# A change to a kernel

A Trainium2 kernel in raw Bass. Each change is traced through the code before it is run; then its result is given, and at the end why.

## The inputs

From the reference program:

~~~python
kernel_name = 'mk_gnn_preln_d1_gnn_r8_5a63aa'
_drawn_inputs = setup_inputs
def setup_inputs(seed: int=0):
    np.random.seed(seed)
    _w = jnp.asarray
    def _rec_inputs():
        import jax
        import jax.numpy as jnp
        _gk = jax.random.key(seed)
        x = -0.000202 + 1 * jax.random.normal(jax.random.fold_in(_gk, 1), (6250, 128), jnp.float32)
        src = jax.random.randint(jax.random.fold_in(_gk, 2), (100000,), 0, 6250, jnp.int32)
        dst = jax.random.randint(jax.random.fold_in(_gk, 3), (100000,), 0, 6250, jnp.int32)
        _o = jnp.argsort(dst, stable=True)
        src = src[_o]
        dst = dst[_o]
        edge_attr_128 = -8.16379e-05 + 0.999858 * jax.random.normal(jax.random.fold_in(_gk, 12), (100000, 128), jnp.float32)
        return (x, src, dst, edge_attr_128)
    x, src, dst, edge_attr_128 = _rec_inputs()
    def _L0_gnn_setup():
        import jax, jax.numpy as jnp
        import numpy as np
        N_NODES = 6250
        N_EDGES = 100000
        D = 128
        RRELU_SLOPE = (1.0 / 8.0 + 1.0 / 3.0) / 2.0
        def _layer(h, edge_feats, src, dst, deg, iso, Wn, Ws, Wi, num_nodes):
            msg = (h[src] + edge_feats) @ Wn.T
            agg = jax.ops.segment_sum(msg, dst, num_segments=num_nodes)
            agg = agg / jnp.maximum(deg, 1.0)[:, None]
            self_msg = jnp.where(iso[:, None], h @ Wi.T, h @ Ws.T)
            x = agg + self_msg
            return jnp.where(x >= 0, x, RRELU_SLOPE * x)
        key = jax.random.key(seed)
        ks = jax.random.split(key, 10)
        s = 1.0 / np.sqrt(D)
        return {'node_feats': jax.random.normal(ks[0], (N_NODES, D), dtype=jnp.float32), 'edge_feats': jax.random.normal(ks[1], (N_EDGES, D), dtype=jnp.float32), 'src': jax.random.randint(ks[2], (N_EDGES,), 0, N_NODES, dtype=jnp.int32), 'dst': jax.random.randint(ks[3], (N_EDGES,), 0, N_NODES, dtype=jnp.int32), 'Wn0': jax.random.uniform(ks[4], (D, D), jnp.float32, -s, s), 'Ws0': jax.random.uniform(ks[5], (D, D), jnp.float32, -s, s), 'Wi0': jax.random.uniform(ks[6], (D, D), jnp.float32, -s, s), 'Wn1': jax.random.uniform(ks[7], (D, D), jnp.float32, -s, s), 'Ws1': jax.random.uniform(ks[8], (D, D), jnp.float32, -s, s), 'Wi1': jax.random.uniform(ks[9], (D, D), jnp.float32, -s, s)}
    _L0_gnn_all = _L0_gnn_setup()
    _L0_gnn_in = {k: v for k, v in _L0_gnn_all.items() if k in ('Wn0', 'Ws0', 'Wi0', 'Wn1', 'Ws1', 'Wi1')}
    del _L0_gnn_all
    return {'x': x, 'src': src, 'dst': dst, 'edge_attr_128': edge_attr_128, 'L0_gnn_Wn0': _L0_gnn_in['Wn0'], 'L0_gnn_Ws0': _L0_gnn_in['Ws0'], 'L0_gnn_Wi0': _L0_gnn_in['Wi0'], 'L0_gnn_Wn1': _L0_gnn_in['Wn1'], 'L0_gnn_Ws1': _L0_gnn_in['Ws1'], 'L0_gnn_Wi1': _L0_gnn_in['Wi1']}
def setup_inputs(seed=0):
    import zlib
    import numpy as np
    out = dict(_drawn_inputs(seed))
    spreads = {}
    factors = {}
    for name, (base, spread) in spreads.items():
        noise = np.random.default_rng([zlib.crc32(name.encode()), seed]).standard_normal(out[name].shape)
        drawn = base * np.exp(spread * noise) if base else spread * noise
        out[name] = jnp.asarray(drawn.astype(out[name].dtype))
    for name, factor in factors.items():
        out[name] = (out[name] * factor).astype(out[name].dtype)
    return out
~~~

## The kernel

This version passes the check below. Parts that the changes do not touch are left out, as marked.

~~~python
import concourse.bass as bass
from concourse import mybir
from contextlib import ExitStack
def gnn_program(nc, x, src, dst, edge_attr, Wn0, Ws0, Wi0, Wn1, Ws1, Wi1, out):
    fp32 = mybir.dt.float32
    bf16 = mybir.dt.bfloat16
    i32 = mybir.dt.int32
    i16 = mybir.dt.int16
    ALU = mybir.AluOpType
    ACT = mybir.ActivationFunctionType
    AX = mybir.AxisListType
    ds = bass.ds
# ... lines 13 to 19 stand in the diff
    WINDOWS = -(-COLS // W)
    TABLE = WINDOWS * W
    TAIL_N = NODES - (BLOCKS - 1) * BLOCK
    NB = 5
    STEPS = BLOCKS // NB
    TILES = 2 * BLOCKS
    UNITS = 16
    CHUNKS = 14
    UNIT = P * CHUNKS
    SPAN = 4
    ALL_CHUNKS = UNITS * CHUNKS
    HALF = ALL_CHUNKS // 2
    CW = 14
    CODES = TILES * CW
    COUNTED = UNITS * UNIT
    SLOTS = 16
    QUADS = 4
    QS = SLOTS // QUADS
    GROUP = P * SLOTS
    FULL = (EDGES - COUNTED) // GROUP
    GROUPS = FULL + 1
    TAIL_P = (EDGES - COUNTED - FULL * GROUP) // SLOTS
# ... lines 42 to 44 left out
    BUILT0 = ALL_CHUNKS
    BUILT = ROUNDS * SLOTS
# ... lines 47 to 53 left out
    assert COUNTED + FULL * GROUP + TAIL_P * SLOTS == EDGES and 0 < TAIL_P <= P
    assert GROUPS == 3 + 4 * ROUNDS and FIRST_B + 2 * ROUNDS - 2 == BLOCKS - 3 and AT_END[4] == AT_END[3] + 1
    assert UNITS // 2 * CHUNKS == HALF and BLOCKS % NB == 0 and TAIL_N % 2 == 0
    G0, G1 = COUNTED, COUNTED + FULL * GROUP
    edge_full = edge_attr[G0:G1, :].rearrange("(g p k) d -> p g (k d)", p=P, k=SLOTS)
    edge_tail = edge_attr[G1:EDGES, :].rearrange("(p k) d -> p (k d)", k=SLOTS)
    edge_unit = edge_attr[0:COUNTED, :].rearrange("(u p k) d -> p u (k d)", p=P, k=CHUNKS)
    x_full = x[0:(BLOCKS - 1) * BLOCK, :].rearrange("(b p j) d -> p b (j d)", p=P, j=2)
    x_tail = x[(BLOCKS - 1) * BLOCK:NODES, :].rearrange("(p j) d -> p (j d)", j=2)
    out_full = out[0:(BLOCKS - 1) * BLOCK, :].rearrange("(b p j) d -> p b (j d)", p=P, j=2)
    out_tail = out[(BLOCKS - 1) * BLOCK:NODES, :].rearrange("(p j) d -> p (j d)", j=2)
    ctx = ExitStack()
    with ctx:
        def sb(name, shape, dt=fp32):
            return ctx.enter_context(nc.sbuf_tensor(name, shape, dt))
        def pb(name, shape):
            return ctx.enter_context(nc.psum_tensor(name, shape, fp32))
        def sem(name):
# ... lines 72 to 78 stand in the diff
        gath = sb("gath", [P, SLOTS, D])
        edge = sb("edge", [P, SLOTS, D])
        hot = sb("hot", [P, SLOTS, W])
        src_sb = sb("src_sb", [P, GROUPS, SLOTS], i32)
        dst_sb = sb("dst_sb", [P, GROUPS, SLOTS])
        idx = sb("idx", [P, SLOTS], i32)
        iota = sb("iota", [P, W])
        ones = sb("ones", [P, P])
# ... lines 87 to 101 stand in the diff
        iota_lane = sb("iota_lane", [P, P], bf16)
        iota_code = sb("iota_code", [P, CODES], i16)
        lane_hot = sb("lane_hot", [P, 2, P], bf16)
        code_hot = sb("code_hot", [P, 2, CODES], bf16)
        base_i = sb("base_i", [1, GROUPS + UNITS], i32)
        mixed_i = sb("mixed_i", [1, 1], i32)
        row_in = sb("row_in", [P, 2, D])
        mean = sb("mean", [P, BLOCK])
        h_lone = sb("h_lone", [P, BLOCK])
        h_met = sb("h_met", [P, BLOCK])
        made = sb("made", [P, BLOCK])
# ... lines 113 to 115 left out
        in_u_hot = u_hot[:, :, :].rearrange("p k w -> p (k w)")
        in_u_edge = u_edge[:, 2:CHUNKS, :].rearrange("p k d -> p (k d)")
        def nth(buffer, i, count=1):
            return buffer[:, i * BLOCK:(i + count) * BLOCK]
# ... lines 120 to 123 left out
        with ExitStack() as setup:
            def setup_sb(name, shape, dt=fp32):
                return setup.enter_context(nc.sbuf_tensor(name, shape, dt))
            dst_i = setup_sb("dst_i", [P, GROUPS, SLOTS], i32)
            w_raw = setup_sb("w_raw", [P, 6, D])
            u_dst_i = setup_sb("u_dst_i", [P, UNITS, CHUNKS], i32)
# ... lines 130 to 136 left out
            c_row = setup_sb("c_row", [1, 2, ALL_CHUNKS])
            c_bad = setup_sb("c_bad", [1, 4, ALL_CHUNKS])
# ... lines 139 to 145 left out
            b_row = setup_sb("b_row", [1, 2, BUILT])
            b_bad = setup_sb("b_bad", [1, 4, BUILT])
# ... lines 148 to 162 left out
        h_parts = sb("h_parts", [P, 3, TILES, D], bf16)
# ... lines 164 to 168 left out
        p_unit = pb("p_unit", [P, 512])
        p_prod = pb("p_prod", [P, 512])
# ... lines 171 to 213 left out
        s_added = sem("s_added")
        u_rows = sem("u_rows")
        u_hots = sem("u_hots")
        u_win = sem("u_win")
        u_win_added = sem("u_win_added")
        u_lane = sem("u_lane")
        u_code = sem("u_code")
        u_gap = sem("u_gap")
# ... lines 222 to 227 stand in the diff
        u_prod_added = sem("u_prod_added")
        x_idx = sem("x_idx")
        x_gath = [sem(f"x_gath{kind}") for kind in range(2)]
        x_edge = [sem(f"x_edge{kind}") for kind in range(2)]
        x_moved = sem("x_moved")
        x_hot = sem("x_hot")
        x_win = sem("x_win")
        x_added = sem("x_added")
# ... lines 236 to 249 left out
        def general(engine):
            engine.wait_ge(s_base, 1)
            return engine.value_load(mixed_i[0:1, 0:1], min_val=0, max_val=1)
        def blocks_of(j, first):
            if first == 0:
                return [(FIRST_B, 0, 2)]
            if first is not None and first < LAG:
# ... lines 257 to 284 left out
        def _(sp):
# ... lines 286 to 311 left out
            def load_edges(q, g, n):
                at = slice(q * QS * D, (q + 1) * QS * D)
                to = edge[:, q * QS:(q + 1) * QS, :].rearrange("p k d -> p (k d)")
                sp.wait_ge(s_used, QUADS * n + (q + 1))
                if g is None:
                    sp.dma_start(to[0:TAIL_P, :], edge_tail[:, at]).then_inc(s_edge[q], 16)
                else:
                    sp.dma_start(to, edge_full[:, ds(g, 1), at].rearrange("p g n -> p (g n)")).then_inc(s_edge[q], 16)
            def store_block(layer, b, i, last=False):
# ... lines 321 to 328 left out
                else:
                    sp.dma_start(h_rows[1][:, ds(b, 1), :].rearrange("p b n -> p (b n)"),
                                 x_sb[:, ds(b, 1), :].rearrange("p b n -> p (b n)")).then_inc(n_store, 16)
                if layer:
                    sp.wait_ge(n_store, 16 * m + 16)
            def unit_rows(u):
                sp.wait_ge(u_win, u + 1)
                sp.dma_start(u_edge[:, :, :].rearrange("p k d -> p (k d)"),
                             edge_unit[:, ds(u, 1), :].rearrange("p u n -> p (u n)")).then_inc(u_rows, 16)
            def counts_of(half):
                return count[:, half, :, :].rearrange("p t w -> p (t w)")
            def store_counts(u, half):
                sp.wait_ge(u_cnt_added, CHUNKS * u + (CHUNKS + 1))
# ... lines 342 to 348 left out
            def end_loads(layer):
# ... lines 350 to 354 left out
                if layer:
                    for i in range(len(AT_END)):
                        to = end_x[:, 2 * i:2 * i + 2, :].rearrange("p k d -> p (k d)")
                        if AT_END[i] == BLOCKS - 1:
                            sp.dma_start(to[0:TAIL_N // 2, :], x_tail).then_inc(n_end_rows, 16)
                        else:
                            sp.dma_start(to, x_full[:, AT_END[i], :]).then_inc(n_end_rows, 16)
# ... lines 362 to 438 left out
            with sp.If(mixed_sp != 0):
# ... lines 440 to 446 left out
                with sp.Fori(0, FULL) as g:
                    sp.wait_ge(x_win, g * (WINDOWS - 1) + 1)
                    sp.dma_start(whole, edge_full[:, ds(g, 1), :].rearrange("p g n -> p (g n)")).then_inc(x_edge[0], 16)
# ... lines 450 to 465 left out
        def _(pool):
# ... lines 467 to 483 left out
            pool.affine_select(out=ident[:, :], in_=ident[:, :], compare_op=ALU.not_equal, fill=1.0,
                               base=0, pattern=[[-1, P]], channel_multiplier=1).then_inc(s_ident, 1)
# ... lines 486 to 489 left out
            pool.memset(count[:, 0, :, :], 0.0).then_inc(s_zeroed, 1)
# ... lines 491 to 505 left out
            for layer in range(2):
# ... lines 507 to 515 left out
                with pool.If(mixed_pool != 0):
                    for kind, (items, slots, _) in enumerate(KINDS):
                        with pool.Fori(0, items) as g:
                            pool.wait_ge(x_idx, g + (layer * (GROUPS + UNITS) + kind * GROUPS + 1))
# ... lines 520 to 523 left out
        def _(act):
# ... lines 525 to 542 left out
            for c in range(STEPS):
# ... lines 544 to 546 left out
                for t in range(2 * NB * c, 2 * NB * (c + 1)):
                    row = x_sb[:, t // 2, (t % 2) * D:(t % 2 + 1) * D]
                    ins = act.activation(row, row, ACT.Relu, bias=shift[:, t:t + 1], scale=rstd[:, t:t + 1])
                ins.then_inc(s_norm, 1)
# ... lines 551 to 555 left out
            def product_out(m, node=p_node, to=made[:, :]):
                act.wait_ge(n_prod, m + 1)
                act.activation(to, node, ACT.Copy).then_inc(n_made, 1)
            def part_of_h(layer, part, c):
                if part:
                    act.wait_ge(s_rest[part - 1], layer * STEPS + c + 1)
                act.activation(h_parts[:, part, 2 * NB * c:2 * NB * (c + 1), :].rearrange("p t d -> p (t d)"),
                               x_sb[:, NB * c:NB * (c + 1), :].rearrange("p b n -> p (b n)"),
                               ACT.Copy).then_inc(s_part[part], 1)
            def code_hots(c, half):
                act.wait_ge(u_cnt, c + 1)
                act.activation(code_hot[:, half, :], iota_code[:, :], ACT.Abs, bias=code[:, ds(c, 1)]).then_inc(u_gap, 1)
# ... lines 568 to 598 left out
            for layer in range(2):
# ... lines 600 to 639 left out
                with act.If(mixed_act != 0):
# ... lines 641 to 644 left out
                    for kind, (items, slots, w0) in enumerate(KINDS):
                        table = (src_sb, u_src)[kind]
                        with act.Fori(0, items) as g:
                            act.wait_ge(x_win, g * (WINDOWS - w0) + (x_start(layer, kind) + 1))
# ... lines 649 to 653 left out
        def _(dve):
            chain = [0]
            def link(ins):
                chain[0] += 1
                ins.then_inc(s_chain, 1)
                dve.wait_ge(s_chain, chain[0])
# ... lines 660 to 664 left out
            def moments(c):
                dve.wait_ge(s_x[c], 32 if c == STEPS - 1 else 16)
                for t in range(2 * NB * c, 2 * NB * (c + 1)):
                    ins = dve.bn_stats(stats[:, t, :], x_sb[:, t // 2, (t % 2) * D:(t % 2 + 1) * D])
                link(ins)
                for t in range(2 * NB * c, 2 * NB * (c + 1)):
                    ins = dve.bn_aggr(mv[:, t, :], stats[:, t, :])
                ins.then_inc(s_mv, 1)
# ... lines 673 to 683 left out
            link(dve.tensor_reduce(ends_part[:, 1, :], dst_sb[:, :, :], AX.X, ALU.max))
            link(dve.tensor_scalar(dst_sb[:, FULL, :], dst_sb[:, FULL, :], 0.0, float(2 * TABLE), ALU.is_lt, ALU.mult))
            link(dve.tensor_tensor(dst_sb[:, FULL, :], dst_sb[:, FULL, :], dst_i[:, FULL, :], ALU.add))
            dve.tensor_reduce(ends_part[:, 0, :], dst_sb[:, :, :], AX.X, ALU.min).then_inc(s_ends_part, 1)
            dve.wait_ge(s_chk, 32)
            link(dve.tensor_copy(u_dst[:, :, :], u_dst_i[:, :, :]))
            built = [t[:, :].unsqueeze(1) for t in (b_src, b_dst, b_tmp, b_tile, b_lane_f, b_code_f)]
            counted = [t[:, :, :] for t in (c_src, c_dst, c_tmp, c_tile, c_lane_f, c_code_f)]
            dve.wait_ge(s_chk_b, 2 * 16 * ROUNDS)
            for (_, c_d, _, _, _, code_f), least, most in ((counted, c_ends[:, 0, :], c_ends[:, 1, :]),
                                                          (built, b_ends[:, 0:1], b_ends[:, 1:2])):
                link(dve.tensor_copy(code_f, c_d))
                link(dve.tensor_reduce(least, code_f, AX.X, ALU.min))
                dve.tensor_reduce(most, code_f, AX.X, ALU.max).then_inc(s_chk_part, 1)
            for (c_s, _, tmp, tile, lane_f, code_f), least in ((counted, c_ends[:, 0, :]), (built, b_ends[:, 0:1])):
                rows_, parts_ = c_s.shape[0], c_s.shape[1]
                link(dve.tensor_scalar(tmp, c_s, 1, 127, ALU.arith_shift_right, ALU.bitwise_and))
                dve.tensor_copy(lane_f, tmp)
                link(dve.tensor_scalar(tile, c_s, 8, 1, ALU.arith_shift_right, ALU.logical_shift_left))
                link(dve.tensor_scalar(tmp, c_s, 1, None, ALU.bitwise_and))
                dve.tensor_tensor(code_f, least.unsqueeze(2).broadcast_to([rows_, parts_, P]), code_f, ALU.subtract)
                link(dve.tensor_tensor(tile, tile, tmp, ALU.add))
                dve.scalar_tensor_tensor(code_f, tile, float(-CW), code_f, ALU.mult, ALU.add).then_inc(s_chk_part, 1)
# ... lines 707 to 709 left out
            dve.wait_ge(s_ends, 1)
            link(dve.tensor_copy(ends[:, :, :], p_blk[0:1, 0:2 * GROUPS].rearrange("o (i g) -> o i g", i=2)))
            dve.wait_ge(s_chk_row, 1)
            link(dve.tensor_copy(c_row[:, :, :], p_unit[0:1, 0:2 * ALL_CHUNKS].rearrange("o (i c) -> o i c", i=2)))
            link(dve.tensor_copy(b_row[:, :, :], p_main[0:1, 0, 0:2 * BUILT].rearrange("o (i c) -> o i c", i=2)))
            dve.wait_ge(s_iota, 1)
            least, most = c_row[:, 0, :], c_row[:, 1, :]
            unit_least = least.rearrange("o (u c) -> o u c", c=CHUNKS)[:, :, 0:1]
# ... lines 718 to 724 stand in the diff
                dve.scalar_tensor_tensor(bad[:, 0, :], hi, float(1 - CW), lo, ALU.add, ALU.subtract)
                dve.scalar_tensor_tensor(bad[:, 1, :], lo, 1.0, hi, ALU.add, ALU.subtract)
                if each == CHUNKS:
                    link(dve.tensor_tensor(bad[:, 2, 1:], hi[:, 0:ALL_CHUNKS - 1], lo[:, 1:], ALU.subtract))
                    link(dve.tensor_copy(bad[:, 2, 0:1], bad[:, 0, 0:1]))
                else:
                    link(dve.tensor_tensor(items(bad[:, 2, :])[:, :, 1:], items(hi)[:, :, 0:each - 1], items(lo)[:, :, 1:],
                                           ALU.subtract))
                    link(dve.tensor_copy(items(bad[:, 2, :])[:, :, 0:1], items(bad[:, 0, :])[:, :, 0:1]))
# ... lines 734 to 740 stand in the diff
            dve.tensor_reduce(worst[:, 1:2], c_bad[:, :, :].rearrange("o i c -> o (i c)"), AX.X, ALU.max)
            dve.tensor_reduce(worst[:, 4:5], b_bad[:, :, :].rearrange("o i c -> o (i c)"), AX.X, ALU.max)
            dve.tensor_reduce(worst[:, 2:3], bound[:, GROUPS:GROUPS + UNITS], AX.X, ALU.max)
            link(dve.tensor_scalar(worst[:, 3:4], most[:, ALL_CHUNKS - 1:ALL_CHUNKS], float(1 - FIRST_B * BLOCK), None,
                                   ALU.add))
            link(dve.tensor_reduce(mixed[:, 0:1], worst[:, 0:5], AX.X, ALU.max))
            link(dve.tensor_scalar(mixed[:, 0:1], mixed[:, 0:1], 0.5, None, ALU.is_gt))
            link(dve.tensor_scalar(mixed[:, 1:2], mixed[:, 0:1], -1.0, 1.0, ALU.mult, ALU.add))
            link(dve.tensor_copy(bases[:, 0:GROUPS], ends[:, 0, :]))
            link(dve.tensor_scalar(bases[:, :], bases[:, :], float(TABLE - W), mixed[:, 1:2], ALU.min, ALU.mult))
            dve.tensor_copy(base_i[:, :], bases[:, :]).then_inc(s_bases, 1)
            dve.tensor_copy(mixed_i[:, :], mixed[:, 0:1]).then_inc(s_base, 1)
            dve.wait_ge(s_bases_t, 1)
            link(dve.tensor_copy(base_all[:, :], p_prod[:, 0:GROUPS + UNITS]))
            dve.tensor_tensor(dst_sb[:, :, :], dst_sb[:, :, :],
                              base_all[:, 0:GROUPS].unsqueeze(2).broadcast_to([P, GROUPS, SLOTS]), ALU.subtract)
            link(dve.tensor_tensor(u_dst[:, :, :], u_dst[:, :, :],
                                   base_all[:, GROUPS:GROUPS + UNITS].unsqueeze(2).broadcast_to([P, UNITS, CHUNKS]),
# ... lines 759 to 769 stand in the diff
                dve.tensor_tensor(into, into, p_main[:, 0, 0:W] if layer else p_main[:, :, 0:W],
                                  ALU.add).then_inc(s_done, 1)
            def base_of(g):
                return dve.value_load(base_i[0:1, ds(g, 1)], min_val=0, max_val=TABLE - W)
            def add_group(layer, g, n):
# ... lines 775 to 783 stand in the diff
                    if after:
                        after(q)
            def lane_hots(c, half):
# ... lines 787 to 808 stand in the diff
                    if s == 0 and not first:
                        add_unit_windows(u - 1)
                    add_counts(CHUNKS * u + 2 * s, count[:, half, :, :], 0)
                    one_hots(u_hot, u_dst, slice(2 * s, 2 * s + 2), u, u_hots)
                    add_counts(CHUNKS * u + (2 * s + 1), count[:, half, :, :], 1)
                if s == 5 and not first:
                    add_product(0, u + (GROUPS - 1), u - 1)
                if s >= 5 and not last:
# ... lines 817 to 819 left out
                    third = slice((s - 5) * TILES // 3, (s - 4) * TILES // 3)
                    dve.memset(count[:, 1 - half, third, :], 0.0).then_inc(u_zero, 1)
            def own_parts(layer, b, own, lone, met):
                rdeg = sums[:, 2, ds(b * BLOCK, BLOCK)].rearrange("f (p j) -> f p j", j=2)
                for to, op in ((lone, ALU.is_gt), (met, ALU.is_lt)):
                    ins = dve.scalar_tensor_tensor(to.rearrange("f (p j) -> f p j", j=2), rdeg, 1.5,
                                                   own.rearrange("f j p -> f p j"), op, ALU.mult)
                ins.then_inc(n_parts, 1)
            def mean_of(to, cols, total):
                return dve.scalar_tensor_tensor(to, sums[:, 2, cols], 1.0, total, ALU.min, ALU.mult)
            def parts(layer, b, i):
                m = i + layer * BLOCKS
                cols = ds(b * BLOCK, BLOCK)
                if layer:
                    mean_of(mean[:, :], cols, sums[:, 1, cols])
                else:
                    at = 3 * m + chain[0]
                    dve.tensor_scalar(sums[:, 2, cols], sums[:, 2, cols], 0.5, None, ALU.max).then_inc(s_chain, 1)
                    dve.tensor_tensor(mean[:, :], sums[:, 0, cols], sums[:, 1, cols], ALU.add).then_inc(s_chain, 1)
                    dve.wait_ge(s_chain, at + 2)
                    mark(dve)
                    dve.reciprocal(sums[:, 2, cols], sums[:, 2, cols]).then_inc(s_chain, 1)
# ... lines 842 to 849 left out
            def rows(layer, b, i):
                dve.wait_ge(n_out, i + (layer * BLOCKS + 1))
                if layer:
                    dve.tensor_tensor(y_rows[:, :, :], p_out, x_in[:, :, :], ALU.add).then_inc(n_rows, 1)
# ... lines 854 to 860 left out
            def end_rdegs():
                for batch in range(2):
                    cols = end_cols(batch)
                    dve.tensor_scalar(sums[:, 2, cols], sums[:, 2, cols], 0.5, None, ALU.max).then_inc(n_wide, 1)
                for batch in range(2):
                    cols = end_cols(batch)
                    dve.wait_ge(n_wide, batch + 1)
                    dve.reciprocal(sums[:, 2, cols], sums[:, 2, cols]).then_inc(n_wide, 1)
            def end_means(layer, batch):
# ... lines 870 to 874 left out
                else:
                    dve.tensor_tensor(means, sums[:, 0, cols], sums[:, 1, cols], ALU.add).then_inc(n_wide, 1)
# ... lines 877 to 881 left out
            def end_rows_out(layer, i):
                dve.wait_ge(n_out, layer * BLOCKS + IN_ROUNDS + i + 1)
                if layer:
                    to = end_x[:, 2 * i:2 * i + 2, :]
                    dve.tensor_tensor(to, end_in[i], to, ALU.add).then_inc(n_rows, 1)
# ... lines 887 to 889 left out
            def end_blocks(layer):
                def act_on(i):
                    leaky(layer, IN_ROUNDS + i, end_made[i])
                dve.wait_ge(s_added, sum(GATHERED[:layer + 1]) + 1)
# ... lines 894 to 901 left out
                dve.wait_ge(u_prod_added, PRODUCTS[layer] + 1)
# ... lines 903 to 910 left out
            def weights_out():
                for i in range(2):
                    dve.wait_ge(s_wt, i + 1)
                    dve.tensor_copy(wT[:, 3 * i:3 * i + 3, :],
                                    p_cnt[:, i, 0:3 * D].rearrange("p (n d) -> p n d", n=3)).then_inc(s_wc, 1)
            def codes_out():
                dve.wait_ge(s_chk_t, 1)
                dve.tensor_copy(lane[:, 0:BUILT0 + BUILT], p_cnt[:, 0, 0:BUILT0 + BUILT])
                link(dve.tensor_copy(code[:, 0:BUILT0 + BUILT], p_cnt[:, 1, 0:BUILT0 + BUILT]))
                dve.sem_inc(s_chk_out, 1)
            def rest_of_h(layer, part, c):
                dve.wait_ge(s_part[part], layer * STEPS + c + 1)
                piece = x_sb[:, NB * c:NB * (c + 1), :].rearrange("p b n -> p (b n)")
                dve.tensor_tensor(piece, piece, h_parts[:, part, 2 * NB * c:2 * NB * (c + 1), :].rearrange(
                    "p t d -> p (t d)"), ALU.subtract).then_inc(s_rest[part], 1)
            def round_(layer, j, first=None):
# ... lines 927 to 929 left out
                for gi in range(4):
                    n = 4 * j + (3 + gi)
                    def after(q, gi=gi):
                        if not layer and (gi or first != 0):
                            u = 2 * j + (gi - 1) // 2
                            unit_step(u, (gi - 1) % 2 * 4 + q, (gi - 1) // 2 % 2, first=(first == 0 and gi in (1, 2)))
                        if gi - 1 in at_group and q == 1:
                            leaky(layer, at_group[gi - 1][1])
                        if gi - 1 in at_group and q == 2:
                            rows(layer, *at_group[gi - 1])
                    group(layer, n, n + n0, after=after)
                    if gi in at_group:
                        dve.wait_ge(s_added, n + (n0 + 1))
                        parts(layer, *at_group[gi])
            def add_built(c):
                for h in range(2):
                    add_counts(c + h, count_b, h)
            def round_1(j, first=None, last=False):
# ... lines 948 to 957 stand in the diff
                        if pos - 1 in blocks and q == 2:
                            rows(1, *blocks[pos - 1])
                        if q == 3:
# ... lines 961 to 974 stand in the diff
                n0 = layer * GROUPS
                if not layer:
                    codes_out()
                    weights_out()
                group(layer, 0, n0, first=True)
                if not layer:
                    mixed_dve = general(dve)
                chained = chain[0]
                with dve.If(mixed_dve == 0):
                    if not layer:
                        for part in range(2):
                            for c in range(STEPS):
                                rest_of_h(0, part, c)
                        dve.wait_ge(s_part[2], STEPS)
                        for h in range(2):
                            lane_hots(h, h)
                        dve.memset(sums[:, 0, 0:COLS], 0.0).then_inc(u_zero, 1)
# ... lines 992 to 998 stand in the diff
                                c = QUADS * (g - 1) + q - part
# ... lines 1000 to 1005 stand in the diff
                        rounds_1(dve, round_1)
                        leaky(1, IN_ROUNDS - 1)
                        rows(1, ROUNDS - 1 - LAG, IN_ROUNDS - 1)
                    else:
                        for j in range(LAG):
                            round_(0, j, first=j)
                        with dve.Fori(LAG, ROUNDS) as j:
                            round_(0, j)
# ... lines 1014 to 1018 left out
                with dve.If(mixed_dve != 0):
                    if not layer:
                        dve.wait_ge(s_h0, 16 * STEPS)
                        dve.memset(sums[:, 0, 0:COLS], 0.0).then_inc(u_zero, 1)
                        dve.wait_ge(u_zero, 1)
                    with dve.Fori(1, GROUPS) as g:
                        group(layer, g, g + n0)
                    add_group(layer, GROUPS - 1, n0 + GROUPS - 1)
                    dve.wait_ge(s_added, n0 + GROUPS + 1)
                    for kind, (items, slots, w0) in enumerate(KINDS):
                        table = (dst_sb, u_dst)[kind]
                        moves = x_start(layer, kind) + layer * (GROUPS + 2 * UNITS) + kind * GROUPS
                        per_item = WINDOWS - w0 + 1 + kind
                        with dve.Fori(0, items) as g:
                            here = table[:, ds(g, 1), :].rearrange("p g k -> p (g k)")
                            if kind:
                                dve.tensor_scalar(here, here, float(W), None, ALU.add).then_inc(x_moved, 1)
                                dve.wait_ge(x_moved, g * per_item + (moves + 1))
                                mark(dve)
                            with dve.Fori(0, WINDOWS - w0) as w:
                                m = g * (WINDOWS - w0) + w + x_start(layer, kind)
                                dve.tensor_scalar(here, here, float(-W), None, ALU.add).then_inc(x_moved, 1)
                                dve.wait_ge(x_moved, g * per_item + w + (moves + kind + 1))
# ... lines 1042 to 1045 left out
                            dve.tensor_scalar(here, here, float((WINDOWS - 1) * W), None, ALU.add).then_inc(x_moved, 1)
# ... lines 1047 to 1053 left out
        def _(pe):
# ... lines 1055 to 1063 left out
            for i in range(2):
# ... lines 1065 to 1067 left out
                ins = nc.tensor.transpose(p_main[0:1, 0, i * BUILT:(i + 1) * BUILT], b_ends[:, i:i + 1], ident[:, :])
            ins.then_inc(s_chk_row, 1)
            pe.wait_ge(s_ends_out, 2)
            for i in range(2):
                ins = nc.tensor.transpose(p_blk[0:1, i * GROUPS:(i + 1) * GROUPS], ends_group[:, i:i + 1],
                                          ident[0:GROUPS, 0:GROUPS])
            ins.then_inc(s_ends, 1)
            pe.wait_ge(s_chk_part, 4)
            for i, (table, b_table) in enumerate(((c_lane_f, b_lane_f), (c_code_f, b_code_f))):
                for h in range(2):
                    nc.tensor.transpose(p_cnt[:, i, h * HALF:(h + 1) * HALF], table[:, h, :], ident[0:HALF, 0:HALF])
                ins = nc.tensor.transpose(p_cnt[:, i, BUILT0:BUILT0 + BUILT], b_table[:, :], ident[:, :])
            ins.then_inc(s_chk_t, 1)
            pe.wait_ge(s_bases, 1)
            nc.tensor.matmul(p_prod[:, 0:GROUPS + UNITS], ones[0:1, :], bases[:, :], start=True,
                             stop=True).then_inc(s_bases_t, 1)
            def turn_weights():
                pe.wait_ge(s_w, 16 * 6)
                pe.wait_ge(s_chk_out, 1)
                for i in range(2):
                    for n in range(3):
                        ins = nc.tensor.transpose(p_cnt[:, i, n * D:(n + 1) * D], w_raw[:, 3 * i + n, :], ident[:, :])
                    ins.then_inc(s_wt, 1)
            def ones_of(hots, k):
                return hots[:, k, :].bitcast(bf16).rearrange("p (w t) -> p w t", t=2)[:, :, 1]
            def slot(layer, k, slots=SLOTS):
                begin, end = k == 0, k == slots - 1
                ins = nc.tensor.matmul(p_main[:, 0, 0:W], gath[:, k, :], hot[:, k, :], start=begin, stop=end)
                if not layer:
                    nc.tensor.matmul(p_main[:, 2, 0:W], ones_b[:, :], ones_of(hot, k), start=begin, stop=end)
                    ins = nc.tensor.matmul(p_main[:, 1, 0:W], edge[:, k, :], hot[:, k, :], start=begin, stop=end)
                return ins
            def group(layer, n, after=None):
                pe.wait_ge(s_added, n + 1)
                for q in range(QUADS):
                    pe.wait_ge(s_hot, QUADS * n + (q + 1))
                    pe.wait_ge(s_gath[q], 16 * QS * n + 16 * QS)
                    if not layer:
                        pe.wait_ge(s_edge[q], 16 * n + 16)
                    for k in range(q * QS, (q + 1) * QS):
                        ins = slot(layer, k)
                    ins.then_inc(s_used, 1)
                    if after:
                        after(q)
            def product(v, counts, t0, t1, ready=None):
                if t0 == 0:
                    pe.wait_ge(u_prod_added, v + 1)
                    pe.wait_ge(*ready)
# ... lines 1116 to 1122 stand in the diff
            def unit_product(u, half, s):
                product(u, count[:, half, :, :], TILES * s // 5, TILES * (s + 1) // 5,
                        (u_cnt_added, CHUNKS * u + (CHUNKS + 1)))
            def chunk(c, h):
                pe.wait_ge(u_lane, c + 1)
                pe.wait_ge(u_code, c + 1)
                pe.wait_ge(u_cnt_added, c + 1)
                for i in range(2):
                    ins = nc.tensor.matmul(p_cnt[:, i, 0:CODES // 2], lane_hot[:, h, :],
                                           code_hot[:, h, i * (CODES // 2):(i + 1) * (CODES // 2)],
                                           start=True, stop=True)
                ins.then_inc(u_cnt, 1)
            UNIT_EDGES = {5: range(0, 7), 6: range(7, 12), 7: range(12, CHUNKS)}
            def unit_step(u, s, half, first=False):
                if s < 7:
                    chunk(CHUNKS * u + 2 * s, 0)
                if s < 5 and not first:
                    unit_product(u - 1, 1 - half, s)
                if s == 5:
                    pe.wait_ge(u_rows, 16 * u + 16)
                    pe.wait_ge(u_win_added, u + 1)
# ... lines 1144 to 1156 stand in the diff
                loads = 16 * (layer + 1)
                pe.wait_ge(n_row_in[layer], loads * i + loads)
                turn(row_in, p_in)
            def turn(rows, to):
                for j in range(2):
                    ins = nc.tensor.transpose(to[:, j, :], rows[:, j, :], ident[:, :])
                ins.then_inc(n_in, 1)
            def products(layer, i, node=p_node, mean=mean, h_met=h_met, h_lone=h_lone):
                pe.wait_ge(n_parts, i + (layer * BLOCKS + 1))
                for n, part in enumerate((mean, h_met, h_lone)):
                    ins = nc.tensor.matmul(node, wT[:, 3 * layer + n, :], part[:, :], start=(n == 0), stop=(n == 2))
                ins.then_inc(n_prod, 1)
            def turn_out(layer, i, buffer=made, to=p_out):
                pe.wait_ge(n_act, i + (layer * BLOCKS + 1))
                pairs = buffer[:, :].rearrange("f (p j) -> f p j", j=2)
                for j in range(2):
                    ins = nc.tensor.transpose(to[:, j, :], pairs[:, :, j], ident[:, :])
                ins.then_inc(n_out, 1)
            def end_blocks(layer):
# ... lines 1176 to 1189 left out
                pe.wait_ge(u_prod_added, PRODUCTS[layer] + 1)
# ... lines 1191 to 1200 left out
            def round_(layer, j, first=None):
                n0 = layer * GROUPS
                at_group = {g: i for _, i, g in blocks_of(j, first)}
                for gi in range(4):
                    if gi in at_group:
                        turn_in(layer, at_group[gi])
                    def after(q, gi=gi):
                        s = gi % 2 * 4 + q
                        if gi in at_group and q == 1:
                            products(layer, at_group[gi])
                        if gi in at_group and q == 2:
                            turn_out(layer, at_group[gi])
                        u = 2 * j + gi // 2
                        unit_step(u, s, gi // 2, first=(first == 0 and gi < 2))
                    group(layer, 4 * j + (n0 + 3 + gi), after=after)
            def round_1(j, first=None, last=False):
                blocks = blocks_1(j, first)
                for pos in range(3):
                    n = 3 * j + (GROUPS + 3 + pos)
                    counts = (count_b, count[:, 0, :, :], count[:, 1, :, :])[pos]
# ... lines 1221 to 1224 left out
                    def after(q, pos=pos, counts=counts, ready=ready):
                        if pos in blocks and q == 1:
                            products(1, blocks[pos][1])
                        if pos in blocks and q == 2:
                            turn_out(1, blocks[pos][1])
                        build = pos > 0 and not last
                        c = SLOTS * j + (BUILT0 + SLOTS + 8 * (pos - 1) + 2 * q)
                        if build:
                            chunk(c, 0)
                        product(3 * j + (UNITS + pos), counts, TILES * q // 4, TILES * (q + 1) // 4, ready)
                        if build:
                            chunk(c + 1, 1)
                    group(1, n, after=after)
            mixed_pe = None
            for layer in range(2):
# ... lines 1240 to 1263 left out
                with pe.If(mixed_pe != 0):
                    with pe.Fori(1, GROUPS) as g:
                        group(layer, g + n0)
                    for kind, (items, slots, w0) in enumerate(KINDS):
                        with pe.Fori(0, items) as g:
                            pe.wait_ge(x_gath[kind], 16 * slots * g + 16 * slots * (items * layer + 1))
                            if not layer:
                                pe.wait_ge(x_edge[kind], 16 * g + 16)
                            mark(pe)
                            with pe.Fori(0, WINDOWS - w0) as w:
# ... lines 1274 to 1276 left out
                                for k in range(slots):
                                    ins = slot(layer, k, slots)
                                ins.then_inc(x_win, 1)
# ... lines 1280 to 1298 left out
~~~

## The check

Each version is built for the chip and then run in the instruction-level simulator with its race detector on. The run must end, and the outputs must be finite and agree with the reference within bounds. A version can fail by a data race, a semaphore race, a deadlock, NaN or inf, wrong values, a read of memory that it has not written, or a refusal by the build. The simulator fills memory that was never written with NaN and refuses most reads of bytes that still belong to an earlier tile.

## Change 1, to the kernel above

~~~diff
--- before.py
+++ after.py
@@ -13,7 +13,8 @@
     P = 128
     NODES, D = x.shape
     EDGES = src.shape[0]
-    W = 140
+    W = 144
+    WU = 128
     BLOCK = 256
     BLOCKS = -(-NODES // BLOCK)
     COLS = BLOCKS * BLOCK
@@ -72,7 +73,7 @@
             return ctx.enter_context(nc.semaphore(name))
         h_dram = [nc.dram_tensor(f"h{layer}_rows", (COLS, D), fp32, kind="Internal").ap() for layer in range(2)]
         h_rows = [h.rearrange("(b p j) d -> p b (j d)", p=P, j=2) for h in h_dram]
-        count_dram = nc.dram_tensor("count_units", (UNITS, P, TILES * W), bf16, kind="Internal").ap()
+        count_dram = nc.dram_tensor("count_units", (UNITS, P, TILES * WU), bf16, kind="Internal").ap()
         count_units = count_dram.rearrange("u p n -> p u n")
         sums = sb("sums", [P, 3, TABLE])
         x_sb = sums[:, 0, 0:COLS].rearrange("p (b n) -> p b n", n=2 * D)
@@ -87,15 +88,15 @@
         ones_b = sb("ones_b", [P, P], bf16)
         ident = sb("ident", [P, P])
         wT = sb("wT", [P, 6, D])
-        u_space = sb("u_space", [P, CHUNKS * (D + W)])
+        u_space = sb("u_space", [P, max(CHUNKS * (D + WU), TILES * W // 2)])
         u_edge = u_space[:, 0:CHUNKS * D].rearrange("p (k d) -> p k d", d=D)
-        u_hot = u_space[:, CHUNKS * D:CHUNKS * (D + W)].rearrange("p (k w) -> p k w", w=W)
+        u_hot = u_space[:, CHUNKS * D:CHUNKS * (D + WU)].rearrange("p (k w) -> p k w", w=WU)
         count_b = u_space[:, 0:TILES * W // 2].bitcast(bf16).rearrange("p (t w) -> p t w", w=W)
         x_in = edge[:, 10:12, :]
         y_rows = edge[:, 12:14, :]
         u_src = sb("u_src", [P, UNITS, CHUNKS], i32)
         u_dst = sb("u_dst", [P, UNITS, CHUNKS])
-        count = sb("count", [P, 2, TILES, W], bf16)
+        count = sb("count", [P, 2, TILES, WU], bf16)
         c_off = sb("c_off", [1, ALL_CHUNKS + BUILT], i32)
         lane = sb("lane", [P, ALL_CHUNKS + BUILT + 2])
         code = sb("code", [P, ALL_CHUNKS + BUILT + 2])
@@ -222,6 +223,7 @@
         u_cnt = sem("u_cnt")
         u_cnt_added = sem("u_cnt_added")
         u_zero = sem("u_zero")
+        b_zero = sem("b_zero")
         u_stored = sem("u_stored")
         u_count = [sem(f"u_count{h}") for h in range(2)]
         u_prod = sem("u_prod")
@@ -718,7 +720,8 @@
             link(dve.tensor_copy(bases[:, GROUPS:GROUPS + UNITS], unit_least.rearrange("o u c -> o (u c)")))
             dve.scalar_tensor_tensor(excess[:, 0, :], ends[:, 1, :], float(1 - W), ends[:, 0, :], ALU.add, ALU.subtract)
             dve.tensor_tensor(excess[:, 1, :], bound[:, 0:GROUPS], ends[:, 0, :], ALU.subtract)
-            for row, bad, each, off in ((c_row, c_bad, CHUNKS, c_off[:, 0:BUILT0]), (b_row, b_bad, SLOTS, c_off[:, BUILT0:])):
+            for row, bad, each, width, off in ((c_row, c_bad, CHUNKS, WU, c_off[:, 0:BUILT0]),
+                                               (b_row, b_bad, SLOTS, W, c_off[:, BUILT0:])):
                 def items(ap, each=each):
                     return ap.rearrange("o (u c) -> o u c", c=each)
                 lo, hi = row[:, 0, :], row[:, 1, :]
@@ -734,7 +737,7 @@
                 link(dve.tensor_tensor(items(bad[:, 3, :]), items(lo),
                                        items(lo)[:, :, 0:1].broadcast_to([1, lo.shape[1] // each, each]), ALU.subtract))
                 link(dve.tensor_copy(off, bad[:, 3, :]))
-                link(dve.tensor_scalar(bad[:, 3, :], bad[:, 3, :], float(CW - W), None, ALU.add))
+                link(dve.tensor_scalar(bad[:, 3, :], bad[:, 3, :], float(CW - width), None, ALU.add))
             link(dve.tensor_tensor(bound[:, GROUPS:GROUPS + UNITS], bound[:, GROUPS:GROUPS + UNITS],
                                    bases[:, GROUPS:GROUPS + UNITS], ALU.subtract))
             dve.tensor_reduce(worst[:, 0:1], excess[:, :, :].rearrange("o i g -> o (i g)"), AX.X, ALU.max)
@@ -759,11 +762,12 @@
                                    ALU.subtract))
             dve.wait_ge(s_zeroed, 1)
             def one_hots(to, table, k, g, s_ready):
+                width = to.shape[2]
                 dve.tensor_tensor(
                     to[:, k, :],
-                    iota[:, :].unsqueeze(1).broadcast_to([P, k.stop - k.start, W]),
+                    iota[:, 0:width].unsqueeze(1).broadcast_to([P, k.stop - k.start, width]),
                     table[:, ds(g, 1), k].rearrange("p g k -> p (g k)").unsqueeze(2).broadcast_to(
-                        [P, k.stop - k.start, W]),
+                        [P, k.stop - k.start, width]),
                     ALU.is_equal).then_inc(s_ready, 1)
             def add_window(layer, start, s_done):
                 into = sums[:, 1, ds(start, W)] if layer else sums[:, :, ds(start, W)]
@@ -775,9 +779,11 @@
                 base = base_of(g)
                 dve.wait_ge(s_used, QUADS * n + 2 * QUADS)
                 add_window(layer, base, s_added)
-            def group(layer, g, n, first=False, after=None, last_g=None):
+            def group(layer, g, n, first=False, after=None, last_g=None, built_added=None):
                 for q in range(QUADS):
                     if q == QUADS - 1 and not first:
+                        if built_added is not None:
+                            dve.wait_ge(u_prod_added, built_added)
                         add_group(layer, g - 1 if last_g is None else last_g, n - 1)
                     dve.wait_ge(s_used, QUADS * n + (q + 1))
                     one_hots(hot, dst_sb, slice(q * QS, (q + 1) * QS), g, s_hot)
@@ -787,22 +793,22 @@
                 dve.tensor_scalar(lane_hot[:, half, :], iota_lane[:, :], lane[:, ds(c, 1)], None,
                                   ALU.is_equal).then_inc(u_lane, 1)
             def add_counts(c, counts, h):
-                off = dve.value_load(c_off[0:1, ds(c, 1)], min_val=0, max_val=W - CW)
+                off = dve.value_load(c_off[0:1, ds(c, 1)], min_val=0, max_val=counts.shape[2] - CW)
                 dve.wait_ge(u_cnt, c + 3)
                 into = counts[:, :, ds(off, CW)].rearrange("p (i t) w -> p i t w", i=2)
                 dve.tensor_tensor(into, into, p_cnt[:, :, 0:CODES // 2].rearrange("p i (t w) -> p i t w", w=CW),
                                   ALU.add).then_inc(u_cnt_added, 1)
                 lane_hots(c + 2, h)
-            def add_product(layer, item, v):
+            def add_product(layer, item, v, width=WU):
                 base = base_of(item)
                 dve.wait_ge(u_prod, v + 1)
-                into = sums[:, layer, ds(base, W)]
-                dve.tensor_tensor(into, into, p_prod[:, 0:W], ALU.add).then_inc(u_prod_added, 1)
+                into = sums[:, layer, ds(base, width)]
+                dve.tensor_tensor(into, into, p_prod[:, 0:width], ALU.add).then_inc(u_prod_added, 1)
             def add_unit_windows(u):
                 base = base_of(u + GROUPS)
                 dve.wait_ge(u_win, u + 2)
-                into = sums[:, 1:3, ds(base, W)]
-                dve.tensor_tensor(into, into, p_unit[:, 0:2 * W].rearrange("p (i w) -> p i w", i=2),
+                into = sums[:, 1:3, ds(base, WU)]
+                dve.tensor_tensor(into, into, p_unit[:, 0:2 * WU].rearrange("p (i w) -> p i w", i=2),
                                   ALU.add).then_inc(u_win_added, 1)
             def unit_step(u, s, half, first=False, last=False):
                 if s < 7:
@@ -948,10 +954,12 @@
                 blocks = blocks_1(j, first)
                 for pos, gi in enumerate(POSITIONS):
                     g, n = 4 * j + (3 + gi), 3 * j + (GROUPS + 3 + pos)
-                    def after(q, pos=pos):
+                    def after(q, pos=pos, n=n):
                         if pos == 0:
                             add_built(SLOTS * j + (BUILT0 + 8 + 2 * q))
                         if pos == 2 and not last:
+                            if q == 0:
+                                dve.wait_ge(b_zero, j + 2)
                             add_built(SLOTS * j + (BUILT0 + SLOTS + 2 * q))
                         if pos - 1 in blocks and q == 1:
                             leaky(1, blocks[pos - 1][1])
@@ -961,14 +969,18 @@
                             if pos == 0 and first != 0:
                                 add_product(1, 2 * j + (GROUPS - 1), 3 * j + (UNITS - 1))
                             if pos == 1:
-                                add_product(1, 4 * j + 4, 3 * j + UNITS)
+                                dve.wait_ge(s_added, n + 1)
+                                add_product(1, 4 * j + 4, 3 * j + UNITS, W)
                                 if not last:
-                                    dve.memset(count_b, 0.0).then_inc(u_zero, 1)
+                                    dve.memset(count_b, 0.0).then_inc(b_zero, 1)
                             if pos == 2:
                                 add_product(1, 2 * j + GROUPS, 3 * j + (UNITS + 1))
-                    group(1, g, n, after=after, last_g=4 * j + 3 if pos == 1 else None)
+                    group(1, g, n, after=after, last_g=4 * j + 3 if pos == 1 else None,
+                          built_added=3 * j + (UNITS + 2) if pos == 2 else None)
                     if pos in blocks:
                         dve.wait_ge(s_added, n + 1)
+                        if pos == 1:
+                            dve.wait_ge(u_prod_added, 3 * j + (UNITS + 2))
                         parts(1, *blocks[pos])
             mixed_dve = None
             for layer in range(2):
@@ -992,7 +1004,7 @@
                         dve.wait_ge(u_zero, 1)
                     else:
                         dve.wait_ge(n_store, 16 * BLOCKS)
-                        dve.memset(count_b, 0.0).then_inc(u_zero, 1)
+                        dve.memset(count_b, 0.0).then_inc(b_zero, 1)
                     for g in range(1, 3):
                         def split(q, g=g):
                             for part in range(2):
@@ -1000,6 +1012,8 @@
                                 if layer and 0 <= c < STEPS:
                                     rest_of_h(1, part, c)
                             if layer and g == 2:
+                                if q == 0:
+                                    dve.wait_ge(b_zero, 1)
                                 add_built(BUILT0 + 2 * q)
                         group(layer, g, g + n0, after=split)
                     if layer:
@@ -1116,7 +1130,7 @@
                     mark(pe)
                 for t in range(t0, t1):
                     for part in range(3):
-                        ins = nc.tensor.matmul(p_prod[:, 0:W], h_parts[:, part, t, :], counts[:, t, :],
+                        ins = nc.tensor.matmul(p_prod[:, 0:counts.shape[2]], h_parts[:, part, t, :], counts[:, t, :],
                                                start=(t == 0 and part == 0), stop=(t == TILES - 1 and part == 2))
                 if t1 == TILES:
                     ins.then_inc(u_prod, 1)
@@ -1144,13 +1158,13 @@
                 if s >= 5:
                     pe.wait_ge(u_hots, 7 * u + s)
                     for k in UNIT_EDGES[s]:
-                        ins = nc.tensor.matmul(p_unit[:, 0:W], u_edge[:, k, :], u_hot[:, k, :], start=(k == 0),
+                        ins = nc.tensor.matmul(p_unit[:, 0:WU], u_edge[:, k, :], u_hot[:, k, :], start=(k == 0),
                                                stop=(k == CHUNKS - 1))
                 if s < 7:
                     chunk(CHUNKS * u + (2 * s + 1), 1)
                 else:
                     for k in range(CHUNKS):
-                        ins = nc.tensor.matmul(p_unit[:, W:2 * W], ones_b[:, :], ones_of(u_hot, k), start=(k == 0),
+                        ins = nc.tensor.matmul(p_unit[:, WU:2 * WU], ones_b[:, :], ones_of(u_hot, k), start=(k == 0),
                                                stop=(k == CHUNKS - 1))
                     ins.then_inc(u_win, 1)
             def turn_in(layer, i):
~~~

### Trace

1. Hunks in order.
- W goes from 140 to 144 and WU = 128 is new. This touches WINDOWS, TABLE, `hot`, `iota` and `sums`.
- `count_dram` rows become TILES*WU.
- `u_space` is sized by a max, `u_hot` is WU wide, and `count_b` stays W wide.
- `count` is WU wide.
- A new semaphore `b_zero`.
- The fit test takes `width`: WU for counted chunks, W for built ones.
- `one_hots` takes its width from `to`.
- DVE `group` gains a `u_prod_added` wait before the last quad's `add_group`.
- `add_counts` bounds `off` by the table width. `add_product` and `add_unit_windows` narrow to WU.
- `round_1` gains waits on `b_zero`, `s_added` and `u_prod_added`. The built product stays W wide, and the memset now increments `b_zero`.
- The layer-1 first memset moves to `b_zero`, with a wait before the first `add_built`.
- PE `product` and the unit matmuls use the new widths in `p_prod` and `p_unit`.

2. Constants. BLOCKS = 25, COLS = 6400, TILES = 50. WINDOWS = ceil(6400/144) = 45, so TABLE = 6480 (it was 46*140 = 6440). COUNTED = 16*1792 = 28672. FULL = 71328//2048 = 34, GROUPS = 35, and the assert gives ROUNDS = 8. BUILT = 128. The printed asserts do not involve W.

3. Space per partition.
- `sums`: +3*40*4 = +480 B.
- `hot`: +16*4*4 = +256 B.
- `iota`: +16 B.
- `count`: −2*50*12*2 = −2400 B.
- `u_space`: from 14*268 = 3752 floats to max(3584, 3600) = 3600 floats, −608 B.

The net falls. `count_b` needs exactly 3600 floats and fits. `in_u_hot` spans 14*128 = 1792 floats, which is 7 BLOCK slices; the earlier 1960 also held only 7 whole ones. Its users on lines 120–123 are left out. In PSUM, 144 and 256 columns both lie under 512.

4. Does the data still select the fast path? Edges are sorted by dst at about 16 per node.
- A unit of 1792 edges spans about 112 nodes. With degree variance 16, the spread is about sqrt(112) = 2.6 nodes scaled by 1, since sd = sqrt(112*16)/16 ≈ 2.6.
- The test requires each chunk's offset ≤ WU − CW = 114. The last chunk starts 13*128 = 1664 edges in, about 104 nodes, sd ≈ 2.5. That margin is 4 sd.
- A group of 2048 edges spans about 128 nodes against 143.
- The last built chunk starts 1920 edges in, about 120 nodes against 130, sd 2.7.

The fast path is expected. Should a test trip, `mixed` selects the general path.

5. Does the test cover the narrower window? Row 0 gives hi ≤ lo + 13, and row 3 gives lo ≤ unit_least + 114. So hi ≤ unit_least + 127, and every dst falls inside the 128 columns of `u_hot` and `count`. `off + CW ≤ 128` matches `max_val=counts.shape[2] - CW`. Bases are clamped at TABLE − W = 6336. Units end below FIRST_B*BLOCK by `worst[:, 3:4]`, and FIRST_B = 22 − 14 = 8, so the limit is 2048 and no unit base is clamped. Node ids stop at 6249, so no group base is clamped either.

6. Does removing increments from `u_zero` starve a waiter? Before the change, layer 1 incremented it once at the start and in 7 rounds. The PE `ready` for `count_b` is on lines 1221–1224 and the SP waits are also left out. The printed `u_zero` wait, `dve.wait_ge(u_zero, 1)`, belongs to layer 0 and is unchanged. PE reads `count_b` only after `add_counts`, which signals `u_cnt_added`. No printed line waits on the removed counts.

7. `b_zero` counts.
- The first memset gives 1, and `split` waits for 1 at g == 2, q == 0.
- Round 0, pos 1, q 3: the memset gives 2. Pos 2, q 0 waits j + 2 = 2.
- Round 3: 5 against 5.
- Round 6: 8 against 8.
- The last round has neither memset nor wait.

Each increment comes before its wait on the same DVE queue, so nothing blocks. At each wait, exactly the needed number of increments has been issued, so only those can meet it.

The write-after-read for the memset: `add_product` waits `u_prod` ≥ v + 1 with v = 3j + 16. Step 8 tests that count against the product that reads `count_b`.

8. Offsets of `u_prod` and `u_prod_added`. PE product v waits `u_prod_added ≥ v + 1`. For v = 0 this needs a pre-increment of 1, so after the add of product v the value is v + 2. `u_prod` reaches v + 1 on completion of product v, and the increment rides on the last matmul. The Trainium skill, "TensorE: Matmul & The Clock Gate", states that matmuls complete in program order, so all reads of `count_b` are finished at that point.

The built product is v = 3j + 16, and its add brings the value to 3j + 18 = 3j + UNITS + 2, which is the new wait. For j = 0 it is 18, for j = 4 it is 30, and for j = 7 it is 39. The wait after pos 1's group and the `built_added` wait in pos 2 both follow that add on DVE. The add of 3j + 17 comes later, in `after(3)` of pos 2. So the value at both waits can only be 3j + 18, and they close without ambiguity.

9. The new `s_added` wait at pos 1, q 3. `group(n)` issues `add_group(.., n − 1)` at q 3, and PE's `wait_ge(s_added, n + 1)` shows that this add yields n + 1. It is issued just before `after(3)`, so the wait is met. For j = 0, n = 39 and the wait is 40. It orders the window add of group 4j + 3 before the product add for group 4j + 4, whose windows overlap in `sums[:, 1]`.

10. Remaining overlapping adds on `sums[:, 1]`. The Trainium skill, "VectorE: DVE Perf Modes", warns that a same-engine read-after-write needs a semaphore.
- Built product 4j + 4 followed by `add_group` of 4j + 5 is closed by `built_added`.
- `parts` after pos 1 is closed by the added wait.
- Unit products at pos 0 and pos 2 land below column 2048 + 128. Group windows start past edge 28672, near node 1790. Late units could overlap early groups, but in round j the unit is 2j or 2j − 1 (nodes near 224j) and the group added is 4j + 2 onward (nodes from about 2048 + 512j). These are disjoint.

In layer 0, the unit adds only narrow.

11. PSUM groups. `p_prod` starts with `start` at t = 0, part = 0 for either width, and the matching add reads the same width: 128 for `count`, and W for `count_b`. In `p_unit`, the group on 0:128 ends at k = 13 in s = 7 before the `start` on 128:256. That start clears bits but not data (the Trainium skill, "PSUM — Partial Sum Buffer"), and all 256 columns read have been written. `ones_of(u_hot, k)` yields 128 columns.

12. General path. It is not expected to run. It shifts by W and uses `hot` through `slot`, and a unit base is 0 there. Its `one_hots` lines are left out.

13. DRAM. `counts_of(half)` is 50*128 = 6400 elements, equal to the `count_dram` row. The zeroing uses whole slices of `count`.

14. Weighing. No printed line gives a fault. The riskiest new access is the W-wide add of the built product into `sums[:, 1]`, closed by `dve.wait_ge(s_added, n + 1)` before it and `dve.wait_ge(u_prod_added, built_added)` after it. Residual risk lies in unprinted uses of `u_zero` and of W on the unit buffers. A pass is forecast.

Verdict before the run: it passes the check (chance of passing: 77 in 100).

### Result

The version passed the check.

## Why change 1 passed

A near version failed with a data race:

~~~text
RaceCondition: Single-core race (core 0)
READ(u_space) without proper synchronization with prior op WRITE(u_space) which is DVE instruction #1263, but this READ is only synchronized with DVE instructions through #1260.
Prior Instruction I-7838 : DVE Memset out=[dt.uint32@u_space_set:[[3600, 128], [1, 3600]]] mode=Const constant=0  update:S[u_zero]++1
Current Instruction I-7856 : DVE TensorTensor out=[dt.bfloat16@u_space_set:R[DVE_tmp_7859][[7200, 128], [144, 50], [1, 14]]] in=[dt.bfloat16@u_space_set:R[DVE_tmp_7859][[7200, 128], [144, 50], [1, 14]], dt.float32@p_cnt_set:[[1024, 128], [512, 2], [1, 350]]] op=AluOpType.add  update:S[u_cnt_added]++1
~~~

From that version to this one:

~~~diff
--- before.py
+++ after.py
@@ -224,4 +224,5 @@
         u_cnt_added = sem("u_cnt_added")
         u_zero = sem("u_zero")
+        b_zero = sem("b_zero")
         u_stored = sem("u_stored")
         u_count = [sem(f"u_count{h}") for h in range(2)]
@@ -958,4 +959,6 @@
                             add_built(SLOTS * j + (BUILT0 + 8 + 2 * q))
                         if pos == 2 and not last:
+                            if q == 0:
+                                dve.wait_ge(b_zero, j + 2)
                             add_built(SLOTS * j + (BUILT0 + SLOTS + 2 * q))
                         if pos - 1 in blocks and q == 1:
@@ -970,5 +973,5 @@
                                 add_product(1, 4 * j + 4, 3 * j + UNITS, W)
                                 if not last:
-                                    dve.memset(count_b, 0.0).then_inc(u_zero, 1)
+                                    dve.memset(count_b, 0.0).then_inc(b_zero, 1)
                             if pos == 2:
                                 add_product(1, 2 * j + GROUPS, 3 * j + (UNITS + 1))
@@ -977,4 +980,6 @@
                     if pos in blocks:
                         dve.wait_ge(s_added, n + 1)
+                        if pos == 1:
+                            dve.wait_ge(u_prod_added, 3 * j + (UNITS + 2))
                         parts(1, *blocks[pos])
             mixed_dve = None
@@ -1000,5 +1005,5 @@
                     else:
                         dve.wait_ge(n_store, 16 * BLOCKS)
-                        dve.memset(count_b, 0.0).then_inc(u_zero, 1)
+                        dve.memset(count_b, 0.0).then_inc(b_zero, 1)
                     for g in range(1, 3):
                         def split(q, g=g):
@@ -1008,4 +1013,6 @@
                                     rest_of_h(1, part, c)
                             if layer and g == 2:
+                                if q == 0:
+                                    dve.wait_ge(b_zero, 1)
                                 add_built(BUILT0 + 2 * q)
                         group(layer, g, g + n0, after=split)
~~~

The easiest place to break is `count_b`, the bf16 view of `u_space`. DVE zeroes it with `dve.memset(count_b, 0.0)` and then adds into it through `add_built` and `add_counts`. Both sit on one queue, and queue order does not make the memset's data visible. The Trainium skill, "VectorE: DVE Perf Modes", states that a same-engine read-after-write needs a semaphore. The message applies the same rule.

In the near version the memset incremented `u_zero` with no DVE wait behind it. I-7838 is that memset: 3600 uint32 words of `u_space`, DVE instruction #1263. I-7856 is the add in `add_counts`, pattern `[144, 50], [1, 14]`, synchronized only through #1260. The message does not name the memset site, but the printed lines point to the one in `round_1`. At `g == 2` the `s_used` wait in `group` already follows group 1's `one_hots`, which DVE issues after the first memset. At pos 2 the `s_used` wait reaches back only to DVE instructions issued before the memset.

This version puts a wait on the memset at both sites. `dve.wait_ge(b_zero, 1)` precedes the first `add_built`, and `dve.wait_ge(b_zero, j + 2)` precedes the adds at pos 2. The count is 1 after the first memset and reaches 8 in round 6. The diff's other new wait, on `u_prod_added` before `parts`, guards `sums` and not `u_space`.

The same memset and add stand in the original kernel, with no printed wait on the memset. The printed lines do not show why the original passed with the memset in `round_1` unguarded. The pass settles nothing about the chip; a chip run is not run.

The trace in hindsight. Step 7 decided it. Its `b_zero` counts hold (1, 2, 5, 8), although it tested only blocking, ambiguity and the memset's write-after-read and never said that the waits order the memset before the add. Step 14 ranked the `sums[:, 1]` add as riskiest; the near run points to `count_b`.

Step 4 is false in "sqrt(112) = 2.6": sqrt(112) is about 10.6, while sqrt(112*16)/16 gives 2.6.

Steps 3, 6 and 12 rested on left-out lines. Step 8 inferred the pre-increment of `u_prod_added`. The pass settles that, on the path that ran, no unprinted wait starves on `u_zero`.

To carry over. When a change alters waits or widths around a DVE memset that a later DVE instruction accumulates into, check that a wait that covers the memset (on its own semaphore, or on one that follows a later DVE instruction) or an explicit drain stands before the first add, at every memset site and, for a wait, with the count of each round.
